# A change to a kernel

A Trainium2 kernel in raw Bass. Each change is traced through the code before it is run; then its result is given, and at the end why.

## The inputs

From the reference program:

~~~python
kernel_name = 'mk_gnn_preln_d2_gnn_r8_0f2cad'
~~~

The reference program's inputs, by name, type and shape:

~~~text
x: float32 [12500, 64]
src: int32 [412500]
dst: int32 [412500]
edge_attr_64: float32 [412500, 64]
edge_type_10: int32 [412500]
edge_type_8: int32 [412500]
L0_gnn_relation_weight: float32 [10, 64, 64]
L0_gnn_res_fc_w: float32 [64, 64]
L0_gnn_res_fc2_w: float32 [64, 64]
L1_gnn_W1: float32 [8, 64, 64]
L1_gnn_root1: float32 [64, 64]
L1_gnn_b1: float32 [64]
L1_gnn_W2: float32 [8, 64, 64]
L1_gnn_root2: float32 [64, 64]
L1_gnn_b2: float32 [64]
~~~

## The kernel

This version passes the check below. Parts that the changes do not touch are left out, as marked.

~~~python
from contextlib import ExitStack
import concourse.bass as bass
# ... lines 3 to 8 stand in the diff
RMAX = bass.bass_isa.ReduceOp.max
P = 128
D = 64
BT = 8
BE = BT * P
W = 64
SLOTS = 4
# ... lines 16 to 22 left out
        self.N, self.E, self.R0, self.R1 = n_nodes, n_edges, r0, r1
        self.NT = 2 * -(-n_nodes // (2 * P))
        self.NPAD = self.NT * P
# ... lines 26 to 28 left out
        self.ROUNDS = -(-self.NREAL // SLOTS)
        self.NB = self.ROUNDS * SLOTS
class Item:
    def __init__(self, i, k, slots, done, used):
        self.i, self.k, self.slots, self.done, self.used = i, k, slots, done, used
        self.slot, self.bank = k % slots, k % 2
        self.number = i * slots + k
    def exists(self, among=None):
        n = self.number
        return not isinstance(n, int) or (n >= 0 and (among is None or n < among))
    def first_use(self):
        return isinstance(self.number, int) and self.number < self.slots
    def count(self):
        return self.done + (self.k + 1)
    def slot_count(self, each):
# ... lines 44 to 55 stand in the diff
        done = eng.snap(j * sh.NB + (sh.NB - SLOTS))
        used = eng.snap(j * sh.ROUNDS + (sh.ROUNDS - 1))
        for k in range(SLOTS + drain):
            step(Item(sh.ROUNDS - 1, k, SLOTS, done, used))
        if at_end:
            at_end(j)
def each_tile(eng, sh, step, drain=0, peeled=1):
    last = sh.NT // 2 - 1
# ... lines 64 to 71 left out
def constants(nc, sem, m):
    s_zero, s_const = sem("ident_zeroed"), sem("constants_ready")
    with nc.Block() as block:
        @block.gpsimd
        def _(pool):
            nc.gpsimd.memset(m.ident[:, :], 0.0).then_inc(s_zero, 1)
            pool.wait_ge(s_zero, 1)
            nc.gpsimd.affine_select(out=m.ident[:, :], in_=m.ident[:, :], compare_op=ALU.not_equal, fill=1.0,
# ... lines 80 to 87 stand in the diff
    real_of = [min(n, sh.NREAL - 1 - g * P) for g, n in enumerate(rows_of)]
    loads_of = [4 * ((r > 0) + (n - r)) * 16 for n, r in zip(rows_of, real_of)]
# ... lines 90 to 95 stand in the diff
        def sb(name, shape, dt):
# ... lines 97 to 115 stand in the diff
                for g in range(NG):
                    n, real = rows_of[g], real_of[g]
                    if g:
                        sp.wait_ge(indexed, 4 * g)
                    for t, a in zip(raw, (src, dst, type0, type1)):
                        if real > 0:
                            sp.dma_start(t[0:real, :], a[g * P * BE:(g * P + real) * BE].rearrange(
                                "(b e) -> b e", e=BE)).then_inc(loaded, 16)
# ... lines 124 to 129 stand in the diff
                    for s in taken:
# ... lines 131 to 147 stand in the diff
                    n = rows_of[g]
                    arrived += loads_of[g]
# ... lines 150 to 156 stand in the diff
                    v.scalar_tensor_tensor(val[0:n, 1, :], r_dst, float(sh.R0), r_t0, ALU.mult, ALU.add
                                           ).then_inc(indexed, 1)
                    v.scalar_tensor_tensor(val[0:n, 2, :], r_src, float(sh.R1), r_t1, ALU.mult, ALU.add
# ... lines 160 to 176 stand in the diff
            @block.scalar
            def _(act):
                for g in range(NG):
                    for t in range(1, BT, 2):
                        take(act, nc.scalar.copy, g, t)
            @block.gpsimd
# ... lines 183 to 189 stand in the diff
                                        channel_multiplier=-BE).then_inc(masked, 1)
                pool.wait_ge(span_lane, 1)
                nc.gpsimd.partition_all_reduce(span_all[:, :], span1[:, :], P, RMAX).then_inc(span_all_ready, 1)
            @block.tensor
            def _(pe):
                for g in range(NG):
                    n = rows_of[g]
# ... lines 197 to 211 left out
def layernorm_relu(nc, sem, sh, name, h, x, scratch, x_dram=None, h_dram=None):
    cleared, loaded, made, root, kept = (sem(f"{name}_{x}") for x in ("cleared", "loaded", "made", "root", "kept"))
    with ExitStack() as local:
        def sb(what):
            return local.enter_context(nc.sbuf_tensor(f"{name}_{what}", [P, sh.NT], F32))
# ... lines 217 to 254 left out
def relation_table(nc, sem, sh, m, name, table, weights, n_rel, h=None, with_h=False, root=None, bias=None):
# ... lines 256 to 262 left out
    stored = [sem(f"{name}_stored{q}") for q in range(2)]
    n_w = 16 * (1 if root is None else 3)
    with ExitStack() as local:
        def sb(what, shape):
            return local.enter_context(nc.sbuf_tensor(f"{name}_{what}", shape, F32))
# ... lines 268 to 271 left out
        rows = sb("rows", [P, 2, n_rel, wide])
# ... lines 273 to 276 left out
        with nc.Block() as block:
# ... lines 278 to 283 left out
                def step(t):
                    sp.wait_ge(rows_ready, t.count())
                    if with_h:
                        sp.wait_ge(copies_ready, t.count())
                    sp.dma_start(table[bass.ds(t.number * P, P), :, :], rows[:, t.slot, :, :]
                                 ).then_inc(stored[t.slot], 16)
# ... lines 290 to 358 left out
            def _(dve):
                def step(t):
                    dve.wait_ge(projected, t.count())
                    if t.back(2).exists():
                        dve.wait_ge(stored[t.slot], t.back(2).slot_count(16))
                    for b in range(banks):
                        last = nc.vector.tensor_copy(
                            rows[:, t.slot, b * per_bank:(b + 1) * per_bank, off:wide],
                            ps_w[t.slot][b][:, 0:per_bank * D].rearrange("p (r o) -> p r o", o=D))
                    last.then_inc(rows_ready, 1)
                each_tile(dve, sh, step)
def hold(eng, m):
    eng.sem_inc(m.held)
def stage_tile(nc, pool, sh, m, t, slots, source, staged, used):
    if t.back(2).exists():
        pool.wait_ge(used, t.back(2).count())
        hold(pool, m)
    nc.gpsimd.tensor_copy(slots[:, t.slot, :], source).then_inc(staged, 1)
# ... lines 377 to 382 stand in the diff
    nc.vector.tensor_scalar(m.base_i[:, :], m.base_i[:, :], W, sh.N, ALU.add, ALU.min).then_inc(moved, 1)
    dve.wait_ge(moved, (j + 1) * 2)
def first_windows(nc, sem, m, name):
    spread = sem(f"{name}_windows")
    with nc.Block() as block:
        @block.sync
        def _(sp):
            sp.dma_start(m.base_f[:, :], m.base_f_dram.rearrange("b a -> (b a)").partition_broadcast(P)
                         ).then_inc(spread, 16)
            sp.dma_start(m.base_i[:, :], m.base_i_dram.rearrange("b a -> a b")).then_inc(spread, 16)
            sp.wait_ge(spread, 32)
def attention_edges(nc, sem, sh, m, table, edge_attr):
# ... lines 395 to 404 stand in the diff
    with ExitStack() as local:
        def sb(name, shape, dt=F32):
            return local.enter_context(nc.sbuf_tensor(name, shape, dt))
# ... lines 408 to 415 stand in the diff
        score = sb("score", [P, SLOTS, BT])
        wgt = sb("wgt", [P, SLOTS, BT, W])
        lane_max = sb("lane_max", [P, SLOTS, W])
        node_max = sb("node_max", [W, SLOTS])
# ... lines 420 to 465 stand in the diff
                v.memset(from_src[:, :, :, 0:D], 1.0).then_inc(cleared, 1)
                v.memset(run_max[:, :], NEG_START).then_inc(cleared, 1)
                v.memset(m.sums[:, :], 0.0).then_inc(cleared, 1)
                dve.wait_ge(cleared, 3)
                def window(b):
                    base = dve.value_load(m.base_i[0:1, bass.ds(b.number, 1)], min_val=0, max_val=sh.N)
# ... lines 472 to 485 stand in the diff
                    dve.wait_ge(tanh_ready, b.count())
                    dve.wait_ge(src_in[b.slot], b.slot_count(16 * BT))
                    e = edge[:, b.slot, :, :]
                    v.tensor_tensor(e, e, from_src[:, b.slot, :, 2 * D:3 * D], ALU.mult).then_inc(prod_ready, 1)
                    dve.wait_ge(prod_ready, b.count())
                    v.tensor_reduce(score[:, b.slot, :], e, AX.X, ALU.add).then_inc(score_ready, 1)
                    dve.wait_ge(score_ready, b.count())
                    dve.wait_ge(unlike_ready, b.count())
# ... lines 494 to 496 left out
                    v.tensor_reduce(lane_max[:, b.slot, :], wg.rearrange("p t w -> p w t"), AX.X, ALU.max
                                    ).then_inc(lane_max_ready, 1)
                def add_sums(b):
                    part = m.sums[:, window(b)]
                    if b.back(1).exists():
                        dve.wait_ge(added, b.back(1).count())
                    dve.wait_ge(scale_ready, b.count())
# ... lines 504 to 516 stand in the diff
                                    ).then_inc(drop_ready, 1)
                    wg = wgt[:, b.slot, :, :]
                    v.tensor_tensor(wg, wg, new_max[:, b.slot, :].unsqueeze(1).to_broadcast(tiles), ALU.subtract
# ... lines 520 to 544 stand in the diff
                                             ).then_inc(weight_ready, 1)
# ... lines 546 to 583 stand in the diff
         "w_zero", "w_in", "w_turned", "w_ready", "staged", "turned", "den", "inv", "nb", "pair", "pair_turned",
         "pair_copied", "mixed", "leak", "kept", "half", "x"))
    with ExitStack() as local:
        def sb(name, shape):
            return local.enter_context(nc.sbuf_tensor(name, shape, F32))
        def psum(name):
            return [local.enter_context(nc.psum_tensor(f"{name}{q}", [P, 512], F32)) for q in range(2)]
# ... lines 591 to 638 left out
                def step(t):
                    a = t.back(1)
                    if a.exists(sh.NT):
                        act.wait_ge(pair_turned, a.count())
                        if a.back(2).exists():
                            act.wait_ge(mixed, a.back(2).count())
                        nc.scalar.copy(pair_t[:, a.slot, :], ps_p[a.slot][:, 0:P]).then_inc(pair_copied, 1)
                    b = t.back(2)
                    if b.exists():
                        act.wait_ge(mixed, b.count())
                        if b.back(2).exists():
                            act.wait_ge(kept, b.back(2).count())
                        nc.scalar.mul(leak[:, b.slot, :], ps_m[b.slot][:, 0:P], LEAK).then_inc(leak_ready, 1)
# ... lines 652 to 680 left out
                def step(t):
                    if t.exists(sh.NT):
                        neighbours(t)
                    if t.back(2).exists():
                        residual(t.back(2))
                each_tile(dve, sh, step, drain=2, peeled=2)
                dve.wait_ge(kept, sh.NT)
def relation_edges(nc, sem, sh, m, name, table):
    loaded = [sem(f"{name}_loaded{q}") for q in range(SLOTS)]
    src_in = [sem(f"{name}_src_in{q}") for q in range(SLOTS)]
    alike_ready, summed, added, moved = (sem(f"{name}_{x}") for x in (
        "alike", "summed", "added", "moved"))
    flat_table = table.rearrange("n r d -> (n r) d")
# ... lines 694 to 701 stand in the diff
        tiles = [P, BT, W]
        with nc.Block() as block:
            @block.sync
            def _(sp):
                def step(b):
                    if not b.first_use():
                        sp.wait_ge(summed, b.back(SLOTS).count())
# ... lines 709 to 723 stand in the diff
                            out=msg[:, b.slot, t, :], out_offset=None, in_=flat_table,
                            in_offset=bass.IndirectOffsetOnAxis(ap=rows[:, b.slot, 2, t:t + 1], axis=0)
                        ).then_inc(src_in[b.slot], 16)
                each_block(pool, sh, passes_of(pool, m), step,
                           at_end=lambda j: pool.wait_ge(summed, (j + 1) * sh.NB))
# ... lines 729 to 737 stand in the diff
                    base = dve.value_load(m.base_i[0:1, bass.ds(b.number, 1)], min_val=0, max_val=sh.N)
                    part = m.sums[0:D, bass.ds(base, W)]
                    if b.back(1).exists():
                        dve.wait_ge(added, b.back(1).count())
                    dve.wait_ge(summed, b.count())
                    nc.vector.tensor_tensor(part, part, ps_sum[b.bank][:, 0:W], ALU.add).then_inc(added, 1)
                def step(b):
                    if b.exists(sh.NB):
                        one_hot(b)
                    if b.back(1).exists():
                        add_sums(b.back(1))
                def end_of_pass(j):
                    next_windows(nc, dve, sh, m, moved, j)
# ... lines 751 to 753 left out
                def step(b):
                    pe.wait_ge(alike_ready, b.count())
                    pe.wait_ge(src_in[b.slot], b.slot_count(16 * BT))
                    if b.back(2).exists():
                        pe.wait_ge(added, b.back(2).count())
                    for t in range(BT):
                        last = nc.tensor.matmul(ps_sum[b.bank][:, 0:W], msg[:, b.slot, t, :], alike[:, b.slot, t, :],
                                                start=(t == 0), stop=(t == BT - 1))
                    last.then_inc(summed, 1)
                each_block(pe, sh, passes_of(pe, m), step)
def output(nc, sem, sh, m, x, out):
    staged, turned, ready, stored = (sem("out_" + x) for x in ("staged", "turned", "ready", "stored"))
    with ExitStack() as local:
        sums_tile = local.enter_context(nc.sbuf_tensor("sums_tile_out", [D, 2, P], F32))
        ps = [local.enter_context(nc.psum_tensor(f"out_ps{q}", [P, 512], F32)) for q in range(2)]
        with nc.Block() as block:
# ... lines 770 to 775 left out
                def step(t):
                    if t.back(2).exists():
                        pe.wait_ge(ready, t.back(2).count())
                    pe.wait_ge(staged, t.count())
                    hold(pe, m)
                    nc.tensor.transpose(ps[t.slot][:, 0:D], sums_tile[:, t.slot, :],
                                        m.ident[0:D, 0:D]).then_inc(turned, 1)
# ... lines 783 to 785 left out
                def step(t):
                    dve.wait_ge(turned, t.count())
                    xx = x[:, bass.ds(t.number, 1), :].rearrange("p a d -> p (a d)")
                    nc.vector.tensor_tensor(xx, xx, ps[t.slot][:, 0:D], ALU.add).then_inc(ready, 1)
                each_tile(dve, sh, step)
            @block.sync
            def _(sp):
                sp.wait_ge(ready, sh.NT)
                whole = sh.N // P
                sp.dma_start(out[0:whole * P, :].rearrange("(t p) d -> p t d", p=P), x[:, 0:whole, :]
                             ).then_inc(stored, 16)
                sp.dma_start(out[whole * P:sh.N, :], x[0:sh.N - whole * P, whole, :]).then_inc(stored, 16)
                sp.wait_ge(stored, 32)
class Shared:
    pass
def build(nc, x, src, dst, edge_attr, type0, type1, w_rel, fc1, fc2, w1, root1, b1, w2, root2, b2, out):
# ... lines 802 to 809 stand in the diff
    table1 = nc.dram_tensor("table1", (sh.NPAD, sh.R1, D), F32, kind="Internal").ap()
    h_dram = nc.dram_tensor("h0", (sh.NPAD, D), F32, kind="Internal").ap()
    with ExitStack() as ctx:
        def sem(name):
            return ctx.enter_context(nc.semaphore(name))
        def sb(name, shape, dt=F32):
# ... lines 816 to 823 stand in the diff
        with nc.sbuf_tensor("x_a", wide, F32) as x_a, nc.sbuf_tensor("h_a", wide, F32) as h_a, \
                nc.sbuf_tensor("sq_a", wide, F32) as sq_a:
            layernorm_relu(nc, sem, sh, "ln0", h_a, x_a, sq_a, x_dram=x, h_dram=h_dram)
            relation_table(nc, sem, sh, m, "tab0", table0, w_rel, sh.R0, h=h_a, with_h=True)
        m.sums = sb("sums", [P, sh.NWIN])
        attention_edges(nc, sem, sh, m, table0, edge_attr)
        x_b = sb("x_b", wide)
        with nc.sbuf_tensor("h_b", wide, F32) as h_b, nc.sbuf_tensor("sq_b", wide, F32) as sq_b:
# ... lines 832 to 870 left out
~~~

## The check

Each version is built for the chip and then run in the instruction-level simulator with its race detector on. The run must end, and the outputs must be finite and agree with the reference within bounds. A version can fail by a data race, a semaphore race, a deadlock, NaN or inf, wrong values, a read of memory that it has not written, or a refusal by the build. The simulator fills memory that was never written with NaN and refuses most reads of bytes that still belong to an earlier tile.

## Change 1, to the kernel above

~~~diff
--- before.py
+++ after.py
@@ -3,6 +3,7 @@
 from concourse import mybir
 F32 = mybir.dt.float32
 I32 = mybir.dt.int32
+BF16 = mybir.dt.bfloat16
 ALU = mybir.AluOpType
 ACT = mybir.ActivationFunctionType
 AX = mybir.AxisListType
@@ -44,12 +45,13 @@
         return (self.used + (self.k // self.slots + 1)) * each
     def back(self, lag):
         return Item(self.i, self.k - lag, self.slots, self.done, self.used)
-def each_block(eng, sh, passes, step, drain=0, at_end=None):
+def each_block(eng, sh, passes, step, drain=0, peeled=1, at_end=None):
     with eng.Fori(0, passes) as j:
-        done, used = eng.snap(j * sh.NB), eng.snap(j * sh.ROUNDS)
-        for k in range(SLOTS):
-            step(Item(0, k, SLOTS, done, used))
-        with eng.Fori(1, sh.ROUNDS - 1) as i:
+        for i in range(peeled):
+            done, used = eng.snap(j * sh.NB + i * SLOTS), eng.snap(j * sh.ROUNDS + i)
+            for k in range(SLOTS):
+                step(Item(i, k, SLOTS, done, used))
+        with eng.Fori(peeled, sh.ROUNDS - 1) as i:
             done, used = eng.snap(j * sh.NB + i * SLOTS), eng.snap(j * sh.ROUNDS + i)
             for k in range(SLOTS):
                 step(Item(i, k, SLOTS, done, used))
@@ -80,8 +82,11 @@
                                     base=0, pattern=[[-1, P]], channel_multiplier=1).then_inc(s_const, 1)
             nc.gpsimd.iota(m.iota[:, :], pattern=[[1, W]], base=0, channel_multiplier=0,
                            allow_small_or_imprecise_dtypes=True).then_inc(s_const, 1)
+            nc.gpsimd.iota(m.lane[:, :], pattern=[[0, 1]], base=0, channel_multiplier=1,
+                           allow_small_or_imprecise_dtypes=True).then_inc(s_const, 1)
             nc.gpsimd.memset(m.ones[:, :], 1.0).then_inc(s_const, 1)
-            pool.wait_ge(s_const, 3)
+            nc.gpsimd.memset(m.ones_bf[:, :], 1.0).then_inc(s_const, 1)
+            pool.wait_ge(s_const, 5)
 def edge_indices(nc, sem, sh, m, src, dst, type0, type1):
     NG = -(-sh.NB // P)
     rows_of = [min(P, sh.NB - g * P) for g in range(NG)]
@@ -90,6 +95,7 @@
     loaded, indexed, masked, turned = sem("idx_loaded"), sem("idx_made"), sem("idx_masked"), sem("idx_turned")
     taken = [sem("idx_taken_v"), sem("idx_taken_s")]
     stored, bounds, spans_ready = sem("idx_stored"), sem("idx_bounds"), sem("idx_spans")
+    near_ready = sem("idx_near")
     span_lane, span_all_ready, span_int, spread = (sem("idx_" + x) for x in (
         "span_lane", "span_all", "span_int", "spread"))
     with ExitStack() as local:
@@ -97,19 +103,21 @@
             return local.enter_context(nc.sbuf_tensor(name, shape, dt))
         raw = [sb(f"raw_{n}", [P, BE], I32) for n in ("src", "dst", "type0", "type1")]
         val = sb("val", [P, 4, BE], F32)
-        rows_i = sb("rows_i", [P, P, 3, BT], I32)
-        rows_d = sb("rows_d", [P, P, BT], F32)
-        bmin, bmax, span1, span_all = (sb(n, [P, 1], F32) for n in ("bmin", "bmax", "span1", "span_all"))
+        rows_i = sb("rows_i", [P, P, 4, BT], I32)
+        bmin, bmax = sb("bmin", [P, 1], F32), sb("bmax", [P, 1], F32)
+        span1, span_all = sb("span1", [P, 2], F32), sb("span_all", [P, 2], F32)
         bmin_i = sb("bmin_i", [P, 1], I32)
-        spans = sb("spans", [P, NG], F32)
+        spans = sb("spans", [P, 2, NG], F32)
+        tbase, tbase_i = sb("tbase", [P, BT], F32), sb("tbase_i", [P, BT], I32)
+        near, near_bf = sb("near", [P, BE], F32), sb("near_bf", [P, BE], BF16)
         ps = [local.enter_context(nc.psum_tensor(f"ps_turn{n}", [P, 4, P], F32)) for n in range(2)]
         def take(eng, copy, g, t):
             n = rows_of[g]
             eng.wait_ge(turned, BT * g + t + 1)
             if g:
-                eng.wait_ge(stored, 64 * g)
-            copy(rows_i[:, 0:n, :, t], ps[t % 2][:, 0:3, 0:n].rearrange("p a b -> p b a")).then_inc(taken[t % 2], 1)
-            copy(rows_d[:, 0:n, t], ps[t % 2][:, 3, 0:n]).then_inc(taken[t % 2], 1)
+                eng.wait_ge(stored, 80 * g)
+            copy(rows_i[:, 0:n, 0:3, t], ps[t % 2][:, 0:3, 0:n].rearrange("p a b -> p b a")).then_inc(taken[t % 2], 1)
+            copy(rows_i[:, 0:n, 3, t].bitcast(F32), ps[t % 2][:, 3, 0:n]).then_inc(taken[t % 2], 1)
         with nc.Block() as block:
             @block.sync
             def _(sp):
@@ -124,6 +132,9 @@
                         for row in range(real, n):
                             sp.dma_start(t[row:row + 1, :], a[sh.E - BE:sh.E].rearrange("(b e) -> b e", e=BE)
                                          ).then_inc(loaded, 16)
+                    sp.wait_ge(near_ready, 5 * (g + 1))
+                    sp.dma_start(m.near_dram[g * P:g * P + n, :], near_bf[0:n, :]).then_inc(stored, 16)
+                    sp.dma_start(m.near_base_dram[g * P:g * P + n, :], tbase_i[0:n, :]).then_inc(stored, 16)
                     sp.wait_ge(bounds, 2 * (g + 1))
                     sp.dma_start(m.base_i_dram[g * P:g * P + n, :], bmin_i[0:n, :]).then_inc(stored, 16)
                     sp.dma_start(m.base_f_dram[g * P:g * P + n, :], bmin[0:n, :]).then_inc(stored, 16)
@@ -131,17 +142,17 @@
                         sp.wait_ge(s, BT * (g + 1))
                     sp.dma_start(m.rows_dram[g * P:g * P + n, :, :].rearrange("b p c -> p b c"),
                                  rows_i[:, 0:n, :, :].rearrange("p b a t -> p b (a t)")).then_inc(stored, 16)
-                    sp.dma_start(m.dst_dram[g * P:g * P + n, :, :].rearrange("b p c -> p b c"),
-                                 rows_d[:, 0:n, :]).then_inc(stored, 16)
-                    sp.wait_ge(stored, 64 * (g + 1))
+                    sp.wait_ge(stored, 80 * (g + 1))
                 sp.dma_start(m.base_f[:, :], m.base_f_dram.rearrange("b a -> (b a)").partition_broadcast(P)
                              ).then_inc(spread, 16)
                 sp.dma_start(m.base_i[:, :], m.base_i_dram.rearrange("b a -> a b")).then_inc(spread, 16)
-                sp.wait_ge(spread, 32)
+                sp.dma_start(m.near_base[:, :], m.near_base_dram.rearrange("(a b) t -> a (b t)", a=1)
+                             ).then_inc(spread, 16)
+                sp.wait_ge(spread, 48)
             @block.vector
             def _(dve):
                 v = nc.vector
-                v.memset(spans[:, :], 0.0).then_inc(spans_ready, 1)
+                v.memset(spans[:, :, :], 0.0).then_inc(spans_ready, 1)
                 dve.wait_ge(spans_ready, 1)
                 arrived = 0
                 for g in range(NG):
@@ -150,7 +161,7 @@
                     dve.wait_ge(loaded, arrived)
                     if g:
                         dve.wait_ge(turned, BT * g)
-                        dve.wait_ge(stored, 64 * g)
+                        dve.wait_ge(stored, 80 * g)
                     r_src, r_dst, r_t0, r_t1 = (t[0:n, :] for t in raw)
                     v.scalar_tensor_tensor(val[0:n, 0, :], r_src, float(sh.R0), r_t0, ALU.mult, ALU.add
                                            ).then_inc(indexed, 1)
@@ -160,17 +171,31 @@
                                            ).then_inc(indexed, 1)
                     v.tensor_copy(val[0:n, 3, :], r_dst).then_inc(indexed, 1)
                     dve.wait_ge(indexed, 4 * (g + 1))
-                    v.tensor_reduce(bmin[0:n, :], val[0:n, 3, :], AX.X, ALU.min).then_inc(bounds, 1)
+                    v.tensor_reduce(tbase[0:n, :], val[0:n, 3, :].rearrange("b (t p) -> b t p", p=P), AX.X, ALU.min
+                                    ).then_inc(near_ready, 1)
                     v.tensor_reduce(bmax[0:n, :], val[0:n, 3, :], AX.X, ALU.max).then_inc(spans_ready, 1)
+                    dve.wait_ge(near_ready, 5 * g + 1)
+                    v.tensor_reduce(bmin[0:n, :], tbase[0:n, :], AX.X, ALU.min).then_inc(bounds, 1)
                     dve.wait_ge(bounds, 2 * g + 1)
                     v.tensor_copy(bmin_i[0:n, :], bmin[0:n, :]).then_inc(bounds, 1)
-                    dve.wait_ge(spans_ready, 2 + 2 * g)
-                    v.tensor_tensor(spans[0:n, g:g + 1], bmax[0:n, :], bmin[0:n, :], ALU.subtract
+                    v.tensor_scalar(tbase[0:n, :], tbase[0:n, :], float(sh.R0), float(sh.NPAD * sh.R0 - P),
+                                    ALU.mult, ALU.min).then_inc(near_ready, 1)
+                    dve.wait_ge(near_ready, 5 * g + 2)
+                    v.tensor_copy(tbase_i[0:n, :], tbase[0:n, :]).then_inc(near_ready, 1)
+                    v.tensor_tensor(near[0:n, :].rearrange("b (t p) -> b t p", p=P),
+                                    val[0:n, 1, :].rearrange("b (t p) -> b t p", p=P),
+                                    tbase[0:n, :].unsqueeze(2).to_broadcast([n, BT, P]), ALU.subtract
+                                    ).then_inc(near_ready, 1)
+                    dve.wait_ge(near_ready, 5 * g + 4)
+                    v.tensor_copy(near_bf[0:n, :], near[0:n, :]).then_inc(near_ready, 1)
+                    dve.wait_ge(spans_ready, 2 + 3 * g)
+                    v.tensor_tensor(spans[0:n, 0, g:g + 1], bmax[0:n, :], bmin[0:n, :], ALU.subtract
                                     ).then_inc(spans_ready, 1)
+                    v.tensor_reduce(spans[0:n, 1, g:g + 1], near[0:n, :], AX.X, ALU.max).then_inc(spans_ready, 1)
                     for t in range(0, BT, 2):
                         take(dve, v.tensor_copy, g, t)
-                dve.wait_ge(spans_ready, 1 + 2 * NG)
-                v.tensor_reduce(span1[:, :], spans[:, :], AX.X, ALU.max).then_inc(span_lane, 1)
+                dve.wait_ge(spans_ready, 1 + 3 * NG)
+                v.tensor_reduce(span1[:, :], spans[:, :, :], AX.X, ALU.max).then_inc(span_lane, 1)
                 dve.wait_ge(span_all_ready, 1)
                 v.tensor_copy(m.span_i[:, :], span_all[0:1, :]).then_inc(span_int, 1)
                 dve.wait_ge(span_int, 1)
@@ -183,7 +208,8 @@
             def _(pool):
                 g = NG - 1
                 pool.wait_ge(bounds, 2 * g + 1)
-                pool.wait_ge(spans_ready, 2 + 2 * g)
+                pool.wait_ge(spans_ready, 2 + 3 * g)
+                pool.wait_ge(near_ready, 5 * g + 1)
                 part = val[0:rows_of[g], 3, :]
                 nc.gpsimd.affine_select(out=part, in_=part, compare_op=ALU.is_ge, fill=-1.0,
                                         base=real_of[g] * BE - sh.OVERLAP, pattern=[[1, BE]],
@@ -377,6 +403,12 @@
 def passes_of(eng, m):
     span = eng.value_load(m.span_i[0:1, 0:1], min_val=0, max_val=m.max_span)
     return eng.snap(span // W + 1)
+def near_or_far(eng, m, program):
+    place = eng.value_load(m.span_i[0:1, 1:2], min_val=0, max_val=m.max_place)
+    with eng.If(place < P):
+        program(True)
+    with eng.Else():
+        program(False)
 def next_windows(nc, dve, sh, m, moved, j):
     nc.vector.tensor_scalar(m.base_f[:, :], m.base_f[:, :], float(W), float(sh.N), ALU.add, ALU.min
                             ).then_inc(moved, 1)
@@ -395,10 +427,11 @@
     loaded = [sem(f"att_loaded{q}") for q in range(SLOTS)]
     src_in = [sem(f"att_src_in{q}") for q in range(SLOTS)]
     dst_in = [sem(f"att_dst_in{q}") for q in range(SLOTS)]
-    (cleared, pre_ready, tanh_ready, prod_ready, score_ready, unlike_ready, masked_ready, lane_max_ready,
+    near_in = [sem(f"att_near_in{q}") for q in range(SLOTS)]
+    (cleared, place_spread, picked, dst_ready, pre_ready, tanh_ready, prod_ready, score_ready, unlike_ready, masked_ready, lane_max_ready,
      max_turned, node_max_ready, diag_ready, max_spread, new_max_ready, drop_ready, kept_ready, shifted_ready,
      weight_ready, scale_ready, summed, scaled, added, moved) = (sem("att_" + x) for x in (
-         "cleared", "pre", "tanh", "prod", "score", "unlike", "masked", "lane_max", "max_turned",
+         "cleared", "place_spread", "picked", "dst", "pre", "tanh", "prod", "score", "unlike", "masked", "lane_max", "max_turned",
          "node_max", "diag", "max_spread", "new_max", "drop", "kept", "shifted", "weight", "scale", "summed",
          "scaled", "added", "moved"))
     flat_table = table.rearrange("n r d -> (n r) d")
@@ -408,8 +441,10 @@
         def psum(name):
             return [local.enter_context(nc.psum_tensor(f"{name}{q}", [P, 512], F32)) for q in range(2)]
         run_max = sb("run_max", [P, sh.NWIN])
-        rows = sb("att_rows", [P, SLOTS, 3, BT], I32)
-        dst = sb("att_dst", [P, SLOTS, BT])
+        rows = sb("att_rows", [P, SLOTS, 4, BT], I32)
+        place = sb("att_place", [1, SLOTS, BE], BF16)
+        near = sb("att_near", [P, SLOTS, BT, D])
+        pick = sb("att_pick", [P, 2, BE])
         from_src = sb("from_src", [P, SLOTS, BT, 3 * D])
         from_dst = sb("from_dst", [P, SLOTS, BT, 2 * D])
         edge = sb("edge", [P, SLOTS, BT, D])
@@ -420,46 +455,63 @@
         diag = sb("diag", [W, SLOTS, W])
         new_max = sb("new_max", [P, SLOTS, W])
         drop = sb("drop", [P, SLOTS, W])
-        ps_turn, ps_spread, ps_sum = psum("ps_turn_"), psum("ps_spread_"), psum("ps_sum_")
+        ps_small = psum("ps_small")
+        ps_turn = [b[0:W, 0:P] for b in ps_small]
+        ps_spread = [b[:, P:P + W] for b in ps_small]
+        ps_sum = [b[:, P + W:P + 2 * W] for b in ps_small]
+        ps_dst = psum("ps_dst")
+        ps_place = [local.enter_context(nc.psum_tensor(f"ps_place{q}", [P, BE], F32)) for q in range(2)]
         tiles = [P, BT, W]
         with nc.Block() as block:
             @block.sync
             def _(sp):
-                def step(b):
-                    if not b.first_use():
-                        sp.wait_ge(masked_ready, b.back(SLOTS).count())
-                    sp.dma_start(rows[:, b.slot, :, :].rearrange("p a t -> p (a t)"),
-                                 m.rows_dram[bass.ds(b.number, 1), :, :].rearrange("b p c -> p (b c)")
-                                 ).then_inc(loaded[b.slot], 16)
-                    sp.dma_start(dst[:, b.slot, :], m.dst_dram[bass.ds(b.number, 1), :, :].rearrange(
-                        "b p c -> p (b c)")).then_inc(loaded[b.slot], 16)
-                    first = b.number * BE
-                    if isinstance(first, int):
-                        first = min(first, sh.E - BE)
-                    sp.dma_start(edge[:, b.slot, :, :], edge_attr[bass.ds(first, BE), :].rearrange(
-                        "(t p) d -> p t d", p=P)).then_inc(loaded[b.slot], 16)
-                each_block(sp, sh, passes_of(sp, m), step,
-                           at_end=lambda j: sp.wait_ge(masked_ready, (j + 1) * sh.NB))
+                def program(near_by):
+                    def step(b):
+                        if not b.first_use():
+                            sp.wait_ge(masked_ready, b.back(SLOTS).count())
+                        sp.dma_start(rows[:, b.slot, :, :].rearrange("p a t -> p (a t)"),
+                                     m.rows_dram[bass.ds(b.number, 1), :, :].rearrange("b p c -> p (b c)")
+                                     ).then_inc(loaded[b.slot], 16)
+                        first = b.number * BE
+                        if isinstance(first, int):
+                            first = min(first, sh.E - BE)
+                        sp.dma_start(edge[:, b.slot, :, :], edge_attr[bass.ds(first, BE), :].rearrange(
+                            "(t p) d -> p t d", p=P)).then_inc(loaded[b.slot], 16)
+                        if near_by:
+                            sp.dma_start(place[:, b.slot, :], m.near_dram[bass.ds(b.number, 1), :]
+                                         ).then_inc(near_in[b.slot], 16)
+                            _, bases = nc.values_load_multi_w_load_instructions(
+                                m.near_base[0:1, bass.ds(b.number * BT, BT)], engines=[mybir.EngineType.SP],
+                                min_val=0, max_val=sh.NPAD * sh.R0 - P)
+                            for t, base in enumerate(bases):
+                                sp.dma_start(near[:, b.slot, t, :], flat_table[bass.ds(base, P), D:2 * D]
+                                             ).then_inc(near_in[b.slot], 16)
+                    each_block(sp, sh, passes_of(sp, m), step,
+                               at_end=lambda j: sp.wait_ge(masked_ready, (j + 1) * sh.NB))
+                near_or_far(sp, m, program)
             @block.gpsimd
             def _(pool):
                 pool.wait_ge(cleared, 3)
-                def step(b):
-                    if not b.first_use():
-                        pool.wait_ge(summed, b.back(SLOTS).count())
-                    pool.wait_ge(loaded[b.slot], b.slot_count(48))
-                    hold(pool, m)
-                    for t in range(BT):
-                        nc.gpsimd.indirect_dma_start(
-                            out=from_dst[:, b.slot, t, :], out_offset=None, in_=flat_table,
-                            in_offset=bass.IndirectOffsetOnAxis(ap=rows[:, b.slot, 1, t:t + 1], axis=0)
-                        ).then_inc(dst_in[b.slot], 16)
-                    for t in range(BT):
-                        nc.gpsimd.indirect_dma_start(
-                            out=from_src[:, b.slot, t, D:3 * D], out_offset=None, in_=flat_table,
-                            in_offset=bass.IndirectOffsetOnAxis(ap=rows[:, b.slot, 0, t:t + 1], axis=0)
-                        ).then_inc(src_in[b.slot], 16)
-                each_block(pool, sh, passes_of(pool, m), step,
-                           at_end=lambda j: pool.wait_ge(summed, (j + 1) * sh.NB))
+                def program(near_by):
+                    def step(b):
+                        if not b.first_use():
+                            pool.wait_ge(summed, b.back(SLOTS).count())
+                        pool.wait_ge(loaded[b.slot], b.slot_count(32))
+                        hold(pool, m)
+                        if not near_by:
+                            for t in range(BT):
+                                nc.gpsimd.indirect_dma_start(
+                                    out=from_dst[:, b.slot, t, :], out_offset=None, in_=flat_table,
+                                    in_offset=bass.IndirectOffsetOnAxis(ap=rows[:, b.slot, 1, t:t + 1], axis=0)
+                                ).then_inc(dst_in[b.slot], 16)
+                        for t in range(BT):
+                            nc.gpsimd.indirect_dma_start(
+                                out=from_src[:, b.slot, t, D:3 * D], out_offset=None, in_=flat_table,
+                                in_offset=bass.IndirectOffsetOnAxis(ap=rows[:, b.slot, 0, t:t + 1], axis=0)
+                            ).then_inc(src_in[b.slot], 16)
+                    each_block(pool, sh, passes_of(pool, m), step,
+                               at_end=lambda j: pool.wait_ge(summed, (j + 1) * sh.NB))
+                near_or_far(pool, m, program)
             @block.vector
             def _(dve):
                 v = nc.vector
@@ -472,14 +524,14 @@
                     return bass.ds(base, W)
                 def node_maximum(b):
                     dve.wait_ge(max_turned, b.count())
-                    v.tensor_reduce(node_max[:, b.slot:b.slot + 1], ps_turn[b.bank][0:W, 0:P], AX.X, ALU.max
+                    v.tensor_reduce(node_max[:, b.slot:b.slot + 1], ps_turn[b.bank], AX.X, ALU.max
                                     ).then_inc(node_max_ready, 1)
                     dve.wait_ge(node_max_ready, b.count())
                     v.tensor_scalar(diag[:, b.slot, :], m.ident[0:W, 0:W], node_max[:, b.slot:b.slot + 1], None,
                                     ALU.mult).then_inc(diag_ready, 1)
                 def scores(b):
                     wg = wgt[:, b.slot, :, :]
-                    v.scalar_tensor_tensor(wg, dst[:, b.slot, :].unsqueeze(2).to_broadcast(tiles),
+                    v.scalar_tensor_tensor(wg, rows[:, b.slot, 3, :].bitcast(F32).unsqueeze(2).to_broadcast(tiles),
                                            m.base_f[:, bass.ds(b.number, 1)],
                                            m.iota[:, :].unsqueeze(1).to_broadcast(tiles),
                                            ALU.subtract, ALU.not_equal).then_inc(unlike_ready, 1)
@@ -504,13 +556,13 @@
                     v.tensor_tensor(part, part, drop[:, b.slot, :], ALU.mult).then_inc(scaled, 1)
                     dve.wait_ge(scaled, b.count())
                     dve.wait_ge(summed, b.count())
-                    v.tensor_tensor(part, part, ps_sum[b.bank][:, 0:W], ALU.add).then_inc(added, 1)
+                    v.tensor_tensor(part, part, ps_sum[b.bank], ALU.add).then_inc(added, 1)
                 def new_maximum(b):
                     part = run_max[:, window(b)]
                     if b.back(1).exists():
                         dve.wait_ge(kept_ready, b.back(1).count())
                     dve.wait_ge(max_spread, b.count())
-                    v.tensor_tensor(new_max[:, b.slot, :], part, ps_spread[b.bank][:, 0:W], ALU.max
+                    v.tensor_tensor(new_max[:, b.slot, :], part, ps_spread[b.bank], ALU.max
                                     ).then_inc(new_max_ready, 1)
                     dve.wait_ge(new_max_ready, b.count())
                     v.tensor_tensor(drop[:, b.slot, :], part, new_max[:, b.slot, :], ALU.subtract
@@ -520,25 +572,37 @@
                                     ).then_inc(shifted_ready, 1)
                     dve.wait_ge(drop_ready, b.count())
                     v.tensor_tensor(part, part, new_max[:, b.slot, :], ALU.max).then_inc(kept_ready, 1)
-                def before_tanh(b):
-                    dve.wait_ge(loaded[b.slot], b.slot_count(48))
+                def pick_rows(b):
+                    dve.wait_ge(place_spread, b.count())
+                    if b.back(2).exists():
+                        dve.wait_ge(dst_ready, b.back(2).count())
+                    v.tensor_scalar(pick[:, b.bank, :], ps_place[b.bank][:, :], m.lane[:, 0:1], None, ALU.is_equal
+                                    ).then_inc(picked, 1)
+                def before_tanh_near(b):
+                    e = edge[:, b.slot, :, :]
+                    dve.wait_ge(loaded[b.slot], b.slot_count(32))
+                    dve.wait_ge(dst_ready, b.count())
+                    v.tensor_tensor(e, e, ps_dst[b.bank][:, :].rearrange("p (t d) -> p t d", d=D), ALU.add
+                                    ).then_inc(pre_ready, 1)
+                def before_tanh_far(b):
+                    e = edge[:, b.slot, :, :]
+                    dve.wait_ge(loaded[b.slot], b.slot_count(32))
                     dve.wait_ge(dst_in[b.slot], b.slot_count(16 * BT))
-                    e = edge[:, b.slot, :, :]
                     v.tensor_tensor(e, e, from_dst[:, b.slot, :, D:2 * D], ALU.add).then_inc(pre_ready, 1)
-                def is_real(b):
-                    return b.exists(sh.NB)
-                def step(b):
-                    for stage, lag in ((node_maximum, 2), (scores, 1), (add_sums, 3), (new_maximum, 2),
-                                       (before_tanh, 0)):
-                        if is_real(b.back(lag)):
-                            stage(b.back(lag))
-                def end_of_pass(j):
-                    next_windows(nc, dve, sh, m, moved, j)
-                each_block(dve, sh, passes_of(dve, m), step, drain=3, at_end=end_of_pass)
+                def program(near_by):
+                    stages = [(node_maximum, 3), (scores, 2), (add_sums, 4), (new_maximum, 3)]
+                    stages += [(before_tanh_near, 1), (pick_rows, 0)] if near_by else [(before_tanh_far, 1)]
+                    def step(b):
+                        for stage, lag in stages:
+                            if b.back(lag).exists(sh.NB):
+                                stage(b.back(lag))
+                    each_block(dve, sh, passes_of(dve, m), step, drain=4, peeled=2,
+                               at_end=lambda j: next_windows(nc, dve, sh, m, moved, j))
+                near_or_far(dve, m, program)
             @block.scalar
             def _(act):
                 def step(b):
-                    p = b.back(2)
+                    p = b.back(3)
                     if p.exists():
                         act.wait_ge(shifted_ready, p.count())
                         nc.scalar.activation(wgt[:, p.slot, :, :], wgt[:, p.slot, :, :], ACT.Exp
@@ -546,38 +610,63 @@
                         act.wait_ge(drop_ready, p.count())
                         nc.scalar.activation(drop[:, p.slot, :], drop[:, p.slot, :], ACT.Exp
                                              ).then_inc(scale_ready, 1)
-                    if b.exists(sh.NB):
-                        act.wait_ge(pre_ready, b.count())
-                        nc.scalar.activation(edge[:, b.slot, :, :], edge[:, b.slot, :, :], ACT.Tanh
+                    q = b.back(1)
+                    if q.exists(sh.NB):
+                        act.wait_ge(pre_ready, q.count())
+                        nc.scalar.activation(edge[:, q.slot, :, :], edge[:, q.slot, :, :], ACT.Tanh
                                              ).then_inc(tanh_ready, 1)
-                each_block(act, sh, passes_of(act, m), step, drain=2)
+                each_block(act, sh, passes_of(act, m), step, drain=3)
             @block.tensor
             def _(pe):
-                def step(b):
-                    p = b.back(2)
-                    if p.exists():
-                        pe.wait_ge(diag_ready, p.count())
-                        if p.back(2).exists():
-                            pe.wait_ge(new_max_ready, p.back(2).count())
-                        nc.tensor.matmul(ps_spread[p.bank][:, 0:W], m.ones[0:W, :], diag[:, p.slot, :],
-                                         start=True, stop=True).then_inc(max_spread, 1)
-                    q = b.back(1)
-                    if q.exists(sh.NB):
-                        pe.wait_ge(lane_max_ready, q.count())
-                        if q.back(2).exists():
-                            pe.wait_ge(node_max_ready, q.back(2).count())
-                        hold(pe, m)
-                        nc.tensor.transpose(ps_turn[q.bank][0:W, 0:P], lane_max[:, q.slot, :], m.ident[:, :]
-                                            ).then_inc(max_turned, 1)
-                    if p.exists():
-                        pe.wait_ge(weight_ready, p.count())
-                        if p.back(2).exists():
-                            pe.wait_ge(added, p.back(2).count())
-                        for t in range(BT):
-                            last = nc.tensor.matmul(ps_sum[p.bank][:, 0:W], from_src[:, p.slot, t, 0:2 * D],
-                                                    wgt[:, p.slot, t, :], start=(t == 0), stop=(t == BT - 1))
-                        last.then_inc(summed, 1)
-                each_block(pe, sh, passes_of(pe, m), step, drain=2)
+                def spread_places(b):
+                    pe.wait_ge(near_in[b.slot], b.slot_count(16 * (1 + BT)))
+                    if b.back(2).exists():
+                        pe.wait_ge(picked, b.back(2).count())
+                    half = BE // 2
+                    for n in range(2):
+                        last = nc.tensor.matmul(ps_place[b.bank][:, n * half:(n + 1) * half], m.ones_bf[:, :],
+                                                place[:, b.slot, n * half:(n + 1) * half], start=True, stop=True)
+                    last.then_inc(place_spread, 1)
+                def spread_maxima(b):
+                    pe.wait_ge(diag_ready, b.count())
+                    if b.back(2).exists():
+                        pe.wait_ge(new_max_ready, b.back(2).count())
+                    nc.tensor.matmul(ps_spread[b.bank], m.ones[0:W, :], diag[:, b.slot, :], start=True, stop=True
+                                     ).then_inc(max_spread, 1)
+                def turn_maxima(b):
+                    pe.wait_ge(lane_max_ready, b.count())
+                    if b.back(2).exists():
+                        pe.wait_ge(node_max_ready, b.back(2).count())
+                    hold(pe, m)
+                    nc.tensor.transpose(ps_turn[b.bank], lane_max[:, b.slot, :], m.ident[:, :]
+                                        ).then_inc(max_turned, 1)
+                def sum_block(b):
+                    pe.wait_ge(weight_ready, b.count())
+                    if b.back(2).exists():
+                        pe.wait_ge(added, b.back(2).count())
+                    for t in range(BT):
+                        last = nc.tensor.matmul(ps_sum[b.bank], from_src[:, b.slot, t, 0:2 * D],
+                                                wgt[:, b.slot, t, :], start=(t == 0), stop=(t == BT - 1))
+                    last.then_inc(summed, 1)
+                def pick_dst(b):
+                    pe.wait_ge(picked, b.count())
+                    if b.back(2).exists():
+                        pe.wait_ge(pre_ready, b.back(2).count())
+                    for t in range(BT):
+                        last = nc.tensor.matmul(ps_dst[b.bank][:, t * D:(t + 1) * D],
+                                                pick[:, b.bank, t * P:(t + 1) * P], near[:, b.slot, t, :],
+                                                start=True, stop=True)
+                    last.then_inc(dst_ready, 1)
+                def program(near_by):
+                    stages = [(spread_places, 0)] if near_by else []
+                    stages += [(spread_maxima, 3), (turn_maxima, 2), (sum_block, 3)]
+                    stages += [(pick_dst, 0)] if near_by else []
+                    def step(b):
+                        for stage, lag in stages:
+                            if b.back(lag).exists(sh.NB):
+                                stage(b.back(lag))
+                    each_block(pe, sh, passes_of(pe, m), step, drain=3, peeled=2)
+                near_or_far(pe, m, program)
 def attention_output(nc, sem, sh, m, x, h, fc1, fc2):
     (w_zero, w_in, w_turned, w_ready, staged, turned, den_ready, inv_ready, nb_ready, pair_ready, pair_turned, pair_copied,
      mixed, leak_ready, kept, half_ready, x_ready) = (sem("out0_" + x) for x in (
@@ -694,8 +783,7 @@
     with ExitStack() as local:
         def sb(what, shape, dt=F32):
             return local.enter_context(nc.sbuf_tensor(f"{name}_{what}", shape, dt))
-        rows = sb("rows", [P, SLOTS, 3, BT], I32)
-        dst = sb("dst", [P, SLOTS, BT])
+        rows = sb("rows", [P, SLOTS, 4, BT], I32)
         msg = sb("msg", [P, SLOTS, BT, D])
         alike = sb("alike", [P, SLOTS, BT, W])
         ps_sum = [local.enter_context(nc.psum_tensor(f"{name}_ps{q}", [D, 512], F32)) for q in range(2)]
@@ -709,15 +797,13 @@
                     sp.dma_start(rows[:, b.slot, :, :].rearrange("p a t -> p (a t)"),
                                  m.rows_dram[bass.ds(b.number, 1), :, :].rearrange("b p c -> p (b c)")
                                  ).then_inc(loaded[b.slot], 16)
-                    sp.dma_start(dst[:, b.slot, :], m.dst_dram[bass.ds(b.number, 1), :, :].rearrange(
-                        "b p c -> p (b c)")).then_inc(loaded[b.slot], 16)
                 each_block(sp, sh, passes_of(sp, m), step, at_end=lambda j: sp.wait_ge(summed, (j + 1) * sh.NB))
             @block.gpsimd
             def _(pool):
                 def step(b):
                     if not b.first_use():
                         pool.wait_ge(summed, b.back(SLOTS).count())
-                    pool.wait_ge(loaded[b.slot], b.slot_count(32))
+                    pool.wait_ge(loaded[b.slot], b.slot_count(16))
                     hold(pool, m)
                     for t in range(BT):
                         nc.gpsimd.indirect_dma_start(
@@ -729,9 +815,9 @@
             @block.vector
             def _(dve):
                 def one_hot(b):
-                    dve.wait_ge(loaded[b.slot], b.slot_count(32))
+                    dve.wait_ge(loaded[b.slot], b.slot_count(16))
                     nc.vector.scalar_tensor_tensor(
-                        alike[:, b.slot, :, :], dst[:, b.slot, :].unsqueeze(2).to_broadcast(tiles),
+                        alike[:, b.slot, :, :], rows[:, b.slot, 3, :].bitcast(F32).unsqueeze(2).to_broadcast(tiles),
                         m.base_f[:, bass.ds(b.number, 1)], m.iota[:, :].unsqueeze(1).to_broadcast(tiles),
                         ALU.subtract, ALU.is_equal).then_inc(alike_ready, 1)
                 def add_sums(b):
@@ -802,8 +888,10 @@
     sh = Shapes(x.shape[0], src.shape[0], w_rel.shape[0], w1.shape[0])
     m = Shared()
     m.max_span = sh.N - 1
-    m.rows_dram = nc.dram_tensor("edge_rows", (sh.NB, P, 3 * BT), I32, kind="Internal").ap()
-    m.dst_dram = nc.dram_tensor("edge_dst", (sh.NB, P, BT), F32, kind="Internal").ap()
+    m.max_place = sh.N * sh.R0
+    m.rows_dram = nc.dram_tensor("edge_rows", (sh.NB, P, 4 * BT), I32, kind="Internal").ap()
+    m.near_dram = nc.dram_tensor("edge_near", (sh.NB, BE), BF16, kind="Internal").ap()
+    m.near_base_dram = nc.dram_tensor("near_base_int", (sh.NB, BT), I32, kind="Internal").ap()
     m.base_i_dram = nc.dram_tensor("base_int", (sh.NB, 1), I32, kind="Internal").ap()
     m.base_f_dram = nc.dram_tensor("base_float", (sh.NB, 1), F32, kind="Internal").ap()
     table0 = nc.dram_tensor("table0", (sh.NPAD, sh.R0, 2 * D), F32, kind="Internal").ap()
@@ -816,8 +904,10 @@
             return ctx.enter_context(nc.sbuf_tensor(name, shape, dt))
         m.held = sem("held")
         m.ident, m.ones, m.iota = sb("ident", [P, P]), sb("ones", [P, P]), sb("iota", [P, W])
+        m.lane, m.ones_bf = sb("lane", [P, 1]), sb("ones_bf", [1, P], BF16)
         m.base_i, m.base_f = sb("base_i", [1, sh.NB], I32), sb("base_f", [P, sh.NB])
-        m.span_i = sb("span_i", [1, 1], I32)
+        m.span_i = sb("span_i", [1, 2], I32)
+        m.near_base = sb("near_base", [1, sh.NB * BT], I32)
         wide = [P, sh.NT, D]
         constants(nc, sem, m)
         edge_indices(nc, sem, sh, m, src, dst, type0, type1)
~~~

### Trace

1. Hunks in order.
- `BF16` is added.
- `each_block` gains `peeled`; the peeled rounds carry integer `b.number`.
- `constants` adds `m.lane` and `m.ones_bf`; `s_const` goes to 5.
- `edge_indices`: new `near_ready`, `tbase`, `tbase_i`, `near`, `near_bf`; `rows_i` grows to 4 planes; `rows_d` is removed; `stored` goes 64→80 per group; `spans` has two planes; `spread` goes to 48.
- Vector part: `bmin` now comes from `tbase`; `tbase` is then scaled in place; `spans_ready` counts 3 per group.
- Pool mask waits are updated.
- `near_or_far` adds an If/Else on `span_i[1]`.
- `attention_edges`: new `place`, `near`, `pick`; `ps_turn`, `ps_spread` and `ps_sum` become column slices of `ps_small`; new `ps_dst` and `ps_place`; `loaded` goes 48→32; new stage lags on DVE, ACT and PE.
- `relation_edges`: `dst` is read from plane 3; `loaded` goes 32→16.
- `build`: new DRAM tensors, `m.near_base`, `span_i` becomes [1,2].

2. Counts in `edge_indices`. Stores per group are near, near_base, base_i, base_f and rows: 5×16 = 80, matching `80 * g`. `near_ready` gets five increments: reduce, scale, `tbase_i` copy, subtract, `near_bf` copy. SP waits `5 * (g + 1)`. The wait `5 * g + 4` needs both the copy and the subtract, since the fifth increment is issued after it. `spans_ready` gets 1 + 3 per group, and the final wait `1 + 3 * NG` agrees. `take` still gives two increments per t, four t per engine, so 8 = `BT`. These counts close.

3. `bmin` and `tbase`. `tensor_reduce(bmin, tbase)` follows `wait_ge(near_ready, 5 * g + 1)`. The in-place `tensor_scalar(tbase…)` follows `dve.wait_ge(bounds, 2 * g + 1)`, so the read of the unscaled `tbase` has completed before the overwrite. The next group's rewrite of `tbase_i` and `near_bf` follows `wait_ge(stored, 80 * g)`. The reduce of `near` into `spans[:,1]` is covered before the next group's rewrite of `near` only by `spans_ready` and intervening waits: at g+1 the subtract into `near` comes before `wait_ge(spans_ready, 2 + 3 * (g+1))`. This is a same-engine write after read. It is separated by `take` copies whose `taken` increments gate the stores that `stored` counts. That chain orders the pair, so no flag is likely.

4. Pool mask of `val[:,3,:]`. Its DVE readers are the `tbase` reduce (`near_ready ≥ 5g+1`) and the `bmax` reduce (`spans_ready ≥ 2+3g`); both are waited on. The subtract reads plane 1, which the mask leaves alone.

5. PSUM space. `ps_small` is 2 banks and `ps_dst` is 2 banks. `ps_place` is [128,1024] fp32, 4 KiB, so 2 banks each and 4 in all. The total is 8 of 8. Each `spread_places` matmul writes 512 columns, one bank. `pick_rows` reads both banks in one instruction and has one PSUM input. `m.ones_bf[:, :]` [1,128] and `place` [1,512] are both bf16 at partition 0.

6. Written-bits in `ps_small`. Do three groups in one bank destroy the accumulation of `ps_sum`? The eight `sum_block` matmuls are issued back to back with `start=(t == 0)`, and no other PE write comes between them. The Trainium skill ("PSUM — Partial Sum Buffer") states that the first matmul clears bits and not data. A later `spread_maxima` or transpose therefore leaves the finished sum readable, and the values survive.

7. Bank sharing. The three slices occupy columns 0:128, 128:192 and 192:256 of one 2 KiB bank per `bank = k % 2`. Before the change they were six separate banks. The same page states that two engines on one bank × quadrant collide even at disjoint columns, and that guards must go by bank.
PE step s: in the near branch `spread_places(s)` first, then `spread_maxima(s-3)`, `turn_maxima(s-2)`, `sum_block(s-3)`, and in the near branch `pick_dst(s)`.
DVE step s: `node_maximum(s-3)`, `scores(s-2)`, `add_sums(s-4)`, `new_maximum(s-3)`, and then the near or far stages.

8. Pairs in one bank, block numbers of equal parity.
- `spread_maxima(b)` waits `diag_ready(b)`, which follows the `ps_turn` read of `node_maximum(b)`. It is ordered against that read.
- `sum_block(b)` waits `weight_ready(b)`, which follows `shifted_ready(b)`. That follows `wait_ge(new_max_ready)`, so the `ps_spread(b)` read is done. It also waits `added(b-2)`.
- `spread_maxima(b)` against `add_sums(b-2)`: the add runs at DVE step b+2 and `node_maximum(b)` at step b+3. `add_sums(b-1)` waits `added(b-2)` only after `node_maximum(b)` in step b+3. The order therefore rests on DVE program order together with the wait on `diag_ready(b)`, which a later DVE compute instruction raises, with no wait on `added`.

9. `turn_maxima(b)` against `add_sums(b-2)`. Take b = 2, bank 0. The transpose into `ps_small[0][0:64, 0:128]` waits `lane_max_ready ≥ count(2)` and `node_max_ready ≥ count(0)`. At DVE step 4 the order is `node_maximum(1)`, `scores(2)` ending in the `lane_max_ready` increment, and then `add_sums(0)`. That stage runs one multiply, waits `scaled` and `summed`, then `v.tensor_tensor(part, part, ps_sum[0], ALU.add)`. This reads bank 0, partitions 0:128, columns 192:256.
On PE at step 4, `spread_maxima(1)` waits `diag_ready(1)`, raised earlier in DVE step 4. `turn_maxima(2)` is then released by the instruction just ahead of `add_sums(0)`.
Does anything hold the add until the transpose is done? The add waits `scale_ready(0)`, `scaled(0)` and `summed(0)`. `summed(0)` comes from `sum_block(0)` at PE step 3, which is before the transpose. `scale_ready(0)` comes from ACT and depends only on DVE step 3.
Does anything hold the transpose until the add is done? It has no wait on `added`. `hold(pe, m)` is only `eng.sem_inc(m.held)`.
So a PE write and a DVE read on bank 0, quadrants 0 and 1, are unordered in both directions.

10. Recurrence. At DVE step 5, `scores(3)` releases `turn_maxima(3)` on bank 1 while `add_sums(1)` reads `ps_sum[1]`. The pair repeats for every b from 2 to NB−1. The stages are common to `program(True)` and `program(False)`, so the branch taken does not matter.

11. Peeling. With lag 4 and `SLOTS = 4`, `p.back(1)` at round 1 reaches number −1. With `peeled=2` that number is an integer and `exists` skips it. From round 2 every back reference is ≥ 0: the DVE minimum is 8−5 and the PE minimum is 8−5. ACT with lag 3 and `peeled=1` reaches 4−3 = 1. In the drain, ACT `p` reaches at most NB−1.

12. New slot reuse. SP reloads `place` and `near` for slot b after `masked_ready(b-4)`. That follows `scores(b-4)`, `tanh`, `pre_ready` and `dst_ready(b-4)`, so the PE readers are finished. `pick` waits `dst_ready(b-2)`, `ps_dst` waits `pre_ready(b-2)`, and `ps_place` waits `picked(b-2)`. `near_in` counts 9×16 per use. `base` is clamped to `NPAD*R0 - P`, which keeps the load in bounds.

13. Deadlock. `pick_rows(s)` needs `spread_places(s)`, the first PE stage of step s. SP's load for s needs `masked_ready(s-4)` from DVE step s−2. PE step s−1 needs only DVE work up to step s−1. No cycle appears.

14. Build. The Trainium skill does not say how `values_load_multi_w_load_instructions`, eight live base registers, or `If` around `Fori` fare in the builder. A refusal is possible but is not shown by the printed lines.

15. Weighing. The unordered transpose into `ps_turn[b.bank]` against the read of `ps_sum[b.bank]` in the same bank exists on every trip from block 2, in both branches. It ranks first. The pairs of steps 3 and 8 are ordered by waits, and a build refusal is unshown. The forecast is failure by a PSUM bank conflict in `attention_edges`.

Verdict before the run: it fails with a data race (chance of passing: 14 in 100).

### Result

The version failed with a data race.

~~~text
PsumBankConflict: PSUM bank conflict (core 0): DVE READ(ps_small0) and the earlier PE WRITE(ps_small0) both use PSUM bank 0, partitions 0-31, and nothing orders them: the earlier instruction is PE instruction #477 and engine DVE is only synchronized with PE instructions through #465.
Prior Instruction I-6341 :  PE Matmult out=[dt.float32@ps_small0_set:[[512, 64], [1, 128]]] in=[dt.float32@ident_set:[[128, 128], [1, 128]], dt.float32@lane_max_set+128:[[256, 128], [1, 64]]] start_tensor_calc=True stop_tensor_calc=True is_transpose=True tile_size=(128, 64) tile_position=(0, 0)  update:S[att_max_turned]++1
Current Instruction I-3980 : DVE TensorTensor wait:S[att_summed]>=R[DVE_tmp_3867] out=[dt.float32@sums_set:R[DVE_tmp_3976][[12564, 128], [1, 64]]] in=[dt.float32@sums_set:R[DVE_tmp_3976][[12564, 128], [1, 64]], dt.float32@ps_small0_set+192:[[512, 128], [1, 64]]] op=AluOpType.add  update:S[att_added]++1
~~~

## Trying a fix

Step 9 found it: PE Matmult I-6341, update att_max_turned, is `turn_maxima(b)`; DVE I-3980, wait att_summed, is `add_sums(b-2)`, reading `ps_small0` from column 192. The transpose must wait for `added(b-2)`. All eight banks are taken, so a wait suits.

~~~diff
--- before.py
+++ after.py
@@ -637,5 +637,5 @@
                     pe.wait_ge(lane_max_ready, b.count())
                     if b.back(2).exists():
-                        pe.wait_ge(node_max_ready, b.back(2).count())
+                        pe.wait_ge(added, b.back(2).count())
                     hold(pe, m)
                     nc.tensor.transpose(ps_turn[b.bank], lane_max[:, b.slot, :], m.ident[:, :]
~~~

Each bank becomes one chain: `turn_maxima(b)`, `node_maximum(b)`, `spread_maxima(b)`, `new_maximum(b)`, `sum_block(b)`, `add_sums(b)`, `turn_maxima(b+2)`. The replaced wait is implied, since DVE waits `node_max_ready` itself before. The add needs `summed` from the PE step before and `scale_ready`, neither behind this transpose, so no cycle appears. The remaining risk is a second fault hidden behind the first, in the near path or the output values. Chance of passing: 88 in 100.

The patched version passed the check.

The run confirms that the one new wait clears the race and hides no second fault that the check sees; the patched version was not run on a chip. The patch cures the fault: the add and the transpose now have a semaphore between them, and all columns of the change stay. It gives up any overlap of `turn_maxima(b)` with `add_sums(b-2)`. Issuing `add_sums` ahead of `scores` on DVE is another place to mend, untested.

## Why change 1 failed

The rule comes from the Trainium skill ("PSUM — Partial Sum Buffer"): two engines on one bank and quadrant collide even at disjoint columns. A chip would be harmed when the two overlap: it raises the collision error and the reader can get wrong data (not run). Before the change the turned maxima and the sums sat in separate banks, so the transpose needed no wait on `added`.

The trace in hindsight. Step 9 decided it. Step 11's "the PE minimum is 8−5" holds: the lag-3 stages look back 2 more, which gives 5, the deepest reach on PE. Step 14's doubt is settled: the kernel was built and ran. Step 8's pair, `spread_maxima(b)` against `add_sums(b-2)`, was ordered already by the wait on `diag_ready(b)`; in the patched version it is ordered too because PE issues `turn_maxima(b)`, with its wait on `added`, one step ahead of `spread_maxima(b)`. Step 3's pair on `near` is unchanged in the patched version and was not flagged: the `taken` increments, the rows store and the wait on `stored` order it.

To carry over. When several PSUM results are packed as column slices of one bank, list every PE write and every DVE or ACT access per bank and 32-partition quadrant, not per slice. Find a semaphore wait, or a chain of them, that orders each cross-engine pair in the same bank and quadrant, including pairs of different slices at different pipeline lags.
